# Selective state-space block with adaptive layer norm and linear attention

A Trainium2 kernel in raw Bass, and a series of changes to it. Each change is traced through the code, then its result is given.

The kernel runs eight batches of 256 tokens through a selective scan, then a linear attention stage with layer norms and a residual. Each batch is cut into U = 16 scan units: ScalarE writes decay factors into one half of the PSUM tensor `ring`, GpSimd writes the scan inputs into a slot of `hs`, VectorE scans in place and multiplies by C, and TensorE transposes and sums the states into `YT`. Every compute engine walks its own loop over `g`, with the steps for other batches placed between the units by `due`. Buffers are allocated by hand, and order between engines comes only from counted semaphores. SP loads the weights and inputs, sends the B and C rows through DRAM to all partitions and stores the result.

## The inputs

The reference program's inputs, by name, type and shape:

~~~text
x: float32 [8, 256, 256]
cond_2048: float32 [8, 512]
mask_BxSx1_fk1: float32 [8, 256, 1]
L0_cond_ln_g: float32 [256]
L0_cond_ln_b: float32 [256]
L0_cond_ada_w: float32 [768, 512]
L0_cond_ada_b: float32 [768]
L0_cond_in_proj_w: float32 [1024, 256]
L0_cond_conv_w: float32 [512, 4]
L0_cond_conv_b: float32 [512]
L0_cond_x_proj_w: float32 [96, 512]
L0_cond_dt_proj_w: float32 [512, 64]
L0_cond_dt_proj_b: float32 [512]
L0_cond_A_log: float32 [512, 16]
L0_cond_D_param: float32 [512]
L0_cond_out_proj_w: float32 [256, 512]
L1_cond_ln_w: float32 [256]
L1_cond_ln_b: float32 [256]
L1_cond_Wq: float32 [256, 256]
L1_cond_bq: float32 [256]
L1_cond_Wk: float32 [256, 256]
L1_cond_bk: float32 [256]
L1_cond_Wv: float32 [256, 256]
L1_cond_bv: float32 [256]
L1_cond_W_emb: float32 [512, 512]
L1_cond_b_emb: float32 [512]
L1_cond_ln2_w: float32 [256]
L1_cond_ln2_b: float32 [256]
L1_cond_W_out: float32 [256, 256]
L1_cond_b_out: float32 [256]
~~~

## The kernel

This version passes the check below. Parts that the changes do not touch are left out, as marked.

~~~python
from contextlib import ExitStack
import concourse.bass as bass
from concourse import mybir
F32 = mybir.dt.float32
BF16 = mybir.dt.bfloat16
ALU = mybir.AluOpType
ACT = mybir.ActivationFunctionType
AX = mybir.AxisListType
P = 128
NB, T, D, DI, N = 8, 256, 256, 512, 16
RANK, TAPS, HEADS = 64, 4, 8
DH = D // HEADS
KC = 512 // P
KD = D // P
DC = DI // P
TC = T // P
NQ = 4
UPC = N // NQ
U = DC * UPC
NU = NQ * T
EPS = 1e-5
BIG = 1e37
MASKED = 1e6
DBUF, XBUF = 5, 3
SPLIT = 65
ONES_ROW = RANK + 2 * N
COLS = {}
_at = 0
for _name, _n in (("A_log", DC * N), ("conv_w", DC * TAPS), ("conv_b", DC), ("D_par", DC), ("ln_g", KD),
                  ("ln_b", KD), ("ada_b", 2 * KD), ("emb_b", 2 * KD), ("ln1_w", KD), ("ln1_b", KD), ("ln2_w", KD),
                  ("ln2_b", KD), ("mask", NB * TC)):
    COLS[_name] = (_at, _at + _n)
    _at += _n
NPAR = _at
FIRST, LAST = -24, NB * U + 26
def due(g, slot):
    b, at = divmod(g - slot, U)
    return b if at == 0 and 0 <= b < NB else None
def build(nc, a, out):
    ctx = ExitStack()
    with ctx:
        def sb(name, shape):
            return ctx.enter_context(nc.sbuf_tensor(name, shape, F32))
        def sbb(name, shape):
            return ctx.enter_context(nc.sbuf_tensor(name, shape, BF16))
        def ps(name, shape):
            return ctx.enter_context(nc.psum_tensor(name, shape, F32))
        def sem(name):
            return ctx.enter_context(nc.semaphore(name))
        par = sb("par", [P, NPAR])
        ident = sb("ident", [P, P])
        blockmask = sb("blockmask", [P, P])
        cT = sb("cT", [P, KC, NB])
# ... lines 54 to 66 left out
        m1s, m1b = sb("m1s", [P, KD, NB]), sb("m1b", [P, KD, NB])
        Aneg = sb("Aneg", [P, DC * N])
        mhalf = sb("mhalf", [P, TC])
        xg = sb("xg", [P, XBUF, TC, D])
        st0, mv0 = sb("st0", [P, TC, 6]), sb("mv0", [P, TC, 2])
        ve0, rs0, nb0 = sb("ve0", [P, TC]), sb("rs0", [P, TC]), sb("nb0", [P, TC])
        xhat = sb("xhat", [P, TC, D])
        xnT = sb("xnT", [P, KD, T])
        u = sb("u", [P, 2, DC, T])
        zs = sb("zs", [P, 2, DC, T])
        xdbl = sb("xdbl", [ONES_ROW + 1, T])
        conv = sb("conv", [P, DC, T])
        vln = conv
        dt, dtu = sb("dt", [P, 2, DC, T]), sb("dtu", [P, 2, DC, T])
        BC = sb("BC", [P, 2, 2 * N, T])
        hs = sb("hs", [P, DBUF, NQ, T])
        yg = sb("yg", [P, DC, T])
        yt = sb("yt", [P, DC, TC, P])
        uD = sb("uD", [P, 2, T])
        x1 = sb("x1", [P, 2, TC, D])
        st1, mv1 = sb("st1", [P, TC, 6]), sb("mv1", [P, TC, 2])
        ve1, rs1, nb1 = sb("ve1", [P, TC]), sb("rs1", [P, TC]), sb("nb1", [P, TC])
        xh = sb("xh", [P, TC, D])
        xT = sb("xT", [P, KD, T])
        qmax, qsum, rq = sb("qmax", [P, TC, HEADS]), sb("qsum", [P, TC, HEADS]), sb("rq", [P, TC, HEADS])
        qe = sb("qe", [P, TC, D])
        kmax, ksum, rk = sb("kmax", [P, KD]), sb("ksum", [P, KD]), sb("rk", [P, KD])
        ke = sb("ke", [P, KD, T])
        vm = sb("vm", [P, TC, D])
        qT, kT = sb("qT", [P, KD, T]), sb("kT", [P, TC, D])
        att = sb("att", [P, KD, P])
        yq = qe
        st2, mv2 = sb("st2", [P, TC, 6]), sb("mv2", [P, TC, 2])
        ve2, rs2, nb2 = sb("ve2", [P, TC]), sb("rs2", [P, TC]), sb("nb2", [P, TC])
        fin = sb("fin", [P, TC, D])
        bc_dram = nc.dram_tensor("bc_rows", (2, 2 * N, T), F32, kind="Internal").ap()
        ring = ps("ring", [P, 2, NQ, T])
        YT = ps("YT", [P, TC, P])
        PX = ps("PX", [P, 2, T])
        PY = ps("PY", [P, 2, T])
        PZ = ps("PZ", [P, 2, T])
        split_f = BC[0:SPLIT, 0, 0:4 * D // T + NB, :].rearrange("p r t -> p (r t)")
        split_b = BC[0:SPLIT, 0, 16:32, :].rearrange("p r t -> p (r t)").bitcast(BF16)
        adaT = BC[:, 1, 0:3 * KC, :].rearrange("p (k s) e -> p k s e", k=KC)
        embT = BC[:, 1, 3 * KC:5 * KC, :].rearrange("p (k s) e -> p k s e", k=KC)
        s_ld_par = sem("ld_par")
        s_ld_ident = sem("ld_ident")
        s_ld_ada = sem("ld_ada")
        s_ld_emb = sem("ld_emb")
        s_ld_win2 = sem("ld_win2")
        s_ld_win = sem("ld_win")
        s_ld_small = sem("ld_small")
        s_ld_w = sem("ld_w")
        s_ld_post = sem("ld_post")
        s_pool_const = sem("pool_const")
        s_sc_ready = sem("sc_ready")
        s_aexp_ready = sem("aexp_ready")
        s_aneg_ready = sem("aneg_ready")
        s_mod_mm = sem("mod_mm")
        s_mod_ready = sem("mod_ready")
        s_emb_mm = sem("emb_mm")
        s_emb_ready = sem("emb_ready")
        s_m0_ready = sem("m0_ready")
        s_gate8_ready = sem("gate8_ready")
# ... lines 131 to 157 left out
        s_dbu_ready = sem("dbu_ready")
        s_scan_done = sem("scan_done")
        s_hc_ready = sem("hc_ready")
        s_y_acc = sem("y_acc")
        s_yt_ready = sem("yt_ready")
# ... lines 163 to 204 left out
        s_fin_ready = sem("fin_ready")
        x_loaded = [sem(f"x_loaded{i}") for i in range(XBUF)]
        bc_loaded = [[sem(f"bc_loaded{i}_{q}") for q in range(UPC)] for i in range(2)]
        s_out_stored = sem("out_stored")
        def pcol(name, lo=0, hi=None):
            s, e = COLS[name]
            return par[:, s + lo:(e if hi is None else s + hi)]
        def over_batches(col):
            return col.unsqueeze(2).to_broadcast([P, col.shape[1], NB])
        block = ctx.enter_context(nc.Block())
        @block.sync
        def _(sp):
            def load_x(b):
                if b >= XBUF:
                    sp.wait_ge(s_x1_ready, b - XBUF + 1)
                sp.dma_start(xg[:, b % XBUF], a["x"][b].rearrange("(c p) d -> p c d", p=P)).then_inc(
                    x_loaded[b % XBUF], 16)
            def broadcast_bc(b):
                if b >= 2:
                    sp.wait_ge(s_dbu_ready, U * (b - 1))
                    sp.wait_ge(s_hc_ready, U * (b - 1))
                if b == 0:
                    sp.wait_ge(s_rows_ready, 6)
                if b == 1:
                    sp.wait_ge(s_emb_mm, 2)
                sp.wait_ge(s_xdbl_ready, b + 1)
                sp.dma_start(bc_dram[b % 2], xdbl[RANK:RANK + 2 * N, :]).then_inc(s_bc_stored, 16)
                sp.wait_ge(s_bc_stored, 16 * (b + 1))
                for q in range(UPC):
                    sp.dma_start(BC[:, b % 2].rearrange("p (h n) t -> p h n t", h=2)[:, :, NQ * q:NQ * q + NQ],
                                 bc_dram[b % 2].rearrange("(h n) t -> h n t", h=2)[:, NQ * q:NQ * q + NQ].unsqueeze(
                                     0).to_broadcast([P, 2, NQ, T])).then_inc(bc_loaded[b % 2][q], 16)
            def store(b):
                sp.wait_ge(s_fin_ready, b + 1)
                sp.dma_start(out[b].rearrange("(c p) d -> p c d", p=P), fin[:, :, :]).then_inc(s_out_stored, 16)
            def load_seg(tile, src, seg, n, sem):
                sp.dma_start(tile, src[:, seg:seg + n].rearrange("(k p) e -> p k e", p=P)).then_inc(sem, 16)
            sp.dma_start(cT[:, :, :], a["cT"].rearrange("(k p) b -> p k b", p=P)).then_inc(s_ld_par, 16)
            sp.dma_start(par[:, :], a["par"]).then_inc(s_ld_par, 16)
            load_x(0)
            load_seg(adaT[:, :, 0], a["ada_wT"], 0, D, s_ld_ada)
            load_seg(adaT[:, :, 1], a["ada_wT"], D, D, s_ld_ada)
            sp.dma_start(ident[:, :], a["ident"]).then_inc(s_ld_ident, 16)
            load_seg(win[:, :, 0:DI], a["in_wT"], 0, DI, s_ld_win)
            load_seg(win[:, :, DI:2 * DI], a["in_wT"], DI, DI, s_ld_win2)
            sp.wait_ge(s_pool_const, 4)
            for p in range(0, SPLIT, 32):
                for i, w in enumerate(("bq", "bk", "bv", "b_out")):
                    sp.dma_start(split_f[p:p + 1, D * i:D * i + D], a[w].unsqueeze(0)).then_inc(s_ld_small, 16)
                sp.dma_start(split_f[p:p + 1, 4 * D:], a["mask_row"]).then_inc(s_ld_small, 16)
            sp.dma_start(wxp[:, :, :], a["xp_wT"].rearrange("(k p) e -> p k e", p=P)).then_inc(s_ld_w, 16)
            sp.dma_start(wdt[0:RANK, :], a["dt_wT"]).then_inc(s_ld_w, 16)
            sp.dma_start(wdt[ONES_ROW:ONES_ROW + 1, :], a["dt_b"].unsqueeze(0)).then_inc(s_ld_w, 16)
            load_x(1)
            sp.dma_start(gb8[:, :], a["ada_b"][2 * D:3 * D].unsqueeze(0).to_broadcast([NB, D])).then_inc(s_ld_emb, 16)
            load_seg(adaT[:, :, 2], a["ada_wT"], 2 * D, D, s_ld_emb)
            load_seg(embT[:, :, 0], a["W_emb"], 0, D, s_ld_emb)
            load_seg(embT[:, :, 1], a["W_emb"], D, D, s_ld_emb)
            broadcast_bc(0)
            sp.dma_start(wo[:, :, :], a["out_wT"].rearrange("(k p) e -> p k e", p=P)).then_inc(s_ld_post, 16)
            for i, w in enumerate(("Wq", "Wk", "Wv", "W_out")):
                sp.dma_start(wqkvo[:, i], a[w].rearrange("(k p) e -> p k e", p=P)).then_inc(s_ld_post, 16)
            sp.dma_start(blockmask[:, :], a["blockmask"]).then_inc(s_ld_post, 16)
            load_x(2)
            for b in range(1, NB + 3):
# ... lines 270 to 273 left out
                if b + 2 < NB:
                    load_x(b + 2)
            sp.wait_ge(s_out_stored, 16 * NB)
        @block.gpsimd
        def _(pool):
            nc.gpsimd.memset(split_f, 0.0).then_inc(s_pool_const, 1)
            pool.wait_ge(s_pool_const, 1)
            nc.gpsimd.memset(wdt[RANK:ONES_ROW, :], 0.0).then_inc(s_pool_const, 1)
            pool.wait_ge(s_pool_const, 2)
            nc.gpsimd.memset(xdbl[ONES_ROW:ONES_ROW + 1, :], 1.0).then_inc(s_pool_const, 1)
            pool.wait_ge(s_pool_const, 3)
            nc.gpsimd.memset(mhalf[:, :], -0.5).then_inc(s_pool_const, 1)
            pool.wait_ge(s_pool_const, 4)
            nc.gpsimd.memset(ones3[:, :], 1.0).then_inc(s_pool_const, 1)
            pool.wait_ge(s_pool_const, 5)
            nc.gpsimd.memset(bias3[:, :, :], 0.0).then_inc(s_pool_const, 1)
            pool.wait_ge(s_pool_const, 6)
            nc.gpsimd.memset(mask3[:, :], 0.0).then_inc(s_pool_const, 1)
            pool.wait_ge(s_pool_const, 7)
            def rstd(ready, b, mv, ve, rs, nb, ve_sem, rs_sem, nbp_sem):
                pool.wait_ge(ready, 2 * TC * (b + 1))
                nc.gpsimd.tensor_scalar(ve[:, :], mv[:, :, 1], EPS, None, ALU.add).then_inc(ve_sem, 1)
                pool.wait_ge(ve_sem, b + 1)
                nc.gpsimd.tensor_tensor(rs[:, :], ve[:, :], mhalf[:, :], ALU.pow).then_inc(rs_sem, 1)
                pool.wait_ge(rs_sem, 2 * b + 1)
                nc.gpsimd.tensor_tensor(nb[:, :], mv[:, :, 0], rs[:, :], ALU.mult).then_inc(nbp_sem, 1)
                pool.wait_ge(nbp_sem, b + 1)
                nc.gpsimd.tensor_scalar(nb[:, :], nb[:, :], -1.0, None, ALU.mult).then_inc(rs_sem, 1)
            def rstd0(b):
                if b >= 1:
                    pool.wait_ge(s_xhat_ready, TC * b)
                rstd(s_st0_ready, b, mv0, ve0, rs0, nb0, s_ve0_ready, s_rs0_ready, s_nbp0)
            def softplus_sum(b, h):
                pool.wait_ge(s_vln_ready, 2 * b + h + 1)
                half = slice(2 * h, 2 * h + 2)
                nc.gpsimd.tensor_tensor(dt[:, b % 2, half], dt[:, b % 2, half], vln[:, half], ALU.add).then_inc(
                    s_dt_sum, 1)
                pool.wait_ge(s_dt_sum, 2 * b + h + 1)
                nc.gpsimd.tensor_tensor(dtu[:, b % 2, half], dt[:, b % 2, half], u[:, b % 2, half],
                                        ALU.mult).then_inc(s_dtu_ready, 1)
                pool.wait_ge(s_dtu_ready, 2 * b + h + 1)
                nc.gpsimd.memset(dt[:, b % 2, half, 0:1], BIG).then_inc(s_dt_ready, 1)
            def softplus_0(b):
                softplus_sum(b, 0)
            def softplus_1(b):
                softplus_sum(b, 1)
            def inputs_of(b, i):
                g, dc, q = U * b + i, i // UPC, i % UPC
                if dc == 0:
                    pool.wait_ge(bc_loaded[b % 2][q], 16 * (b // 2 + 1))
                if g >= DBUF:
                    pool.wait_ge(s_y_acc, g - DBUF + 1)
                nc.gpsimd.tensor_tensor(
                    hs[:, g % DBUF], dtu[:, b % 2, dc, :].unsqueeze(1).to_broadcast([P, NQ, T]),
                    BC[:, b % 2, NQ * q:NQ * q + NQ, :], ALU.mult).then_inc(s_dbu_ready, 1)
            def residual(b):
                pool.wait_ge(s_gated, b + 1)
                nc.gpsimd.tensor_tensor(x1[:, b % 2], x1[:, b % 2], xg[:, b % XBUF], ALU.add).then_inc(s_x1_ready, 1)
            def rstd1(b):
                if b >= 1:
                    pool.wait_ge(s_xh_ready, TC * b)
                rstd(s_st1_ready, b, mv1, ve1, rs1, nb1, s_ve1_ready, s_rs1_ready, s_nbp1)
            def rstd2(b):
                if b >= 1:
                    pool.wait_ge(s_yh_ready, TC * b)
                rstd(s_st2_ready, b, mv2, ve2, rs2, nb2, s_ve2_ready, s_rs2_ready, s_nbp2)
            for g in range(FIRST, LAST):
                if 0 <= g < NB * U:
                    inputs_of(g // U, g % U)
# ... lines 343 to 348 left out
        def _(act):
            def setup():
                act.wait_ge(s_ld_par, 32)
                nc.scalar.activation(cT[:, :, :], cT[:, :, :], ACT.Silu).then_inc(s_sc_ready, 1)
                nc.scalar.activation(Aneg[:, :], pcol("A_log"), ACT.Exp).then_inc(s_aexp_ready, 1)
            def normalize(dst, src, rs, nb, ready):
                for c in range(TC):
                    nc.scalar.activation(dst[:, c, :], src[:, c, :], ACT.Identity, bias=nb[:, c:c + 1],
                                         scale=rs[:, c:c + 1]).then_inc(ready, 1)
            def normalize0(b):
                act.wait_ge(s_rs0_ready, 2 * b + 2)
                if b >= 1:
                    act.wait_ge(s_xT_mm, b)
                normalize(xhat, xg[:, b % XBUF], rs0, nb0, s_xhat_ready)
            def modulated(b):
                act.wait_ge(s_xT_mm, b + 1)
                if b == 0:
                    act.wait_ge(s_m0_ready, 2 * KD)
                for k in range(KD):
                    nc.scalar.activation(xnT[:, k, :], PX[:, k, :], ACT.Identity, bias=m0b[:, k, b:b + 1],
                                         scale=m0s[:, k, b:b + 1]).then_inc(s_xn_ready, 1)
            def conv_last_tap(b, h):
                act.wait_ge(s_xz_mm, 4 * b + h + 1)
                if b >= 1:
                    act.wait_ge(s_dt_sum, 2 * b)
                for e in range(2):
                    dc = 2 * h + e
                    nc.scalar.activation(conv[:, dc, :], PX[:, e, :], ACT.Identity, bias=pcol("conv_b", dc, dc + 1),
                                         scale=pcol("conv_w", TAPS * dc + 3, TAPS * dc + 4)).then_inc(s_conv0_ready, 1)
            def copy_z(b):
                act.wait_ge(s_xz_mm, 4 * b + 3)
                if b >= 2:
                    act.wait_ge(s_yg_ready, 2 * (b - 1))
                nc.scalar.activation(zs[:, b % 2, 0:2, :], PX[:, :, :], ACT.Copy).then_inc(s_z_ready, 1)
            def silu_z(b):
                act.wait_ge(s_z_ready, 3 * b + 1)
                nc.scalar.activation(zs[:, b % 2, 0:2, :], zs[:, b % 2, 0:2, :], ACT.Silu).then_inc(s_z_ready, 1)
                act.wait_ge(s_xz_mm, 4 * b + 4)
                nc.scalar.activation(zs[:, b % 2, 2:4, :], PX[:, :, :], ACT.Silu).then_inc(s_z_ready, 1)
            def silu_u(b):
                act.wait_ge(s_tap_done, 3 * DC * (b + 1))
                if b >= 2:
                    act.wait_ge(s_uD_ready, DC * (b - 1))
                nc.scalar.activation(u[:, b % 2], conv[:, :, :], ACT.Silu).then_inc(s_u_ready, 1)
            def copy_xdbl(b):
                act.wait_ge(s_xp_mm, b + 1)
                if b >= 1:
                    act.wait_ge(s_bc_stored, 16 * b)
                nc.scalar.activation(xdbl[0:ONES_ROW, :], PX[0:ONES_ROW, 0, :], ACT.Copy).then_inc(s_xdbl_ready, 1)
# ... lines 398 to 407 left out
                nc.scalar.activation(vln[:, half], vln[:, half], ACT.Exp, scale=-1.0).then_inc(s_vexp_ready, 1)
                act.wait_ge(s_vexp_ready, 2 * b + h + 1)
                nc.scalar.activation(vln[:, half], vln[:, half], ACT.Ln, bias=1.0).then_inc(s_vln_ready, 1)
            def skip_term(b, dc):
                if DC * b + dc >= 2:
                    act.wait_ge(s_uD_added, DC * b + dc - 1)
                nc.scalar.activation(uD[:, dc % 2, :], u[:, b % 2, dc, :], ACT.Copy,
                                     scale=pcol("D_par", dc, dc + 1)).then_inc(s_uD_ready, 1)
            def decays(b, i):
                g, dc, q = U * b + i, i // UPC, i % UPC
                if i % (U // 2) == 0:
                    act.wait_ge(s_dt_ready, 2 * b + i // (U // 2) + 1)
                if g == 0:
                    act.wait_ge(s_aneg_ready, 1)
                if g >= 2:
                    act.wait_ge(s_scan_done, g - 1)
                for j in range(NQ):
                    c = N * dc + NQ * q + j
                    ins = nc.scalar.activation(ring[:, g % 2, j, :], dt[:, b % 2, dc, :], ACT.Exp,
                                               scale=Aneg[:, c:c + 1])
                ins.then_inc(s_da_ready, 1)
            def normalize1(b):
                act.wait_ge(s_rs1_ready, 2 * b + 2)
                if b >= 1:
                    act.wait_ge(s_yT_mm, b)
                normalize(xh, x1[:, b % 2], rs1, nb1, s_xh_ready)
            def normalize2(b):
                act.wait_ge(s_rs2_ready, 2 * b + 2)
                act.wait_ge(s_x1T_mm, b + 1)
                normalize(xh, yq, rs2, nb2, s_yh_ready)
            def norm1(b):
                act.wait_ge(s_x1T_mm, b + 1)
                if b >= 1:
                    act.wait_ge(s_o_mm, b)
                for k in range(KD):
                    nc.scalar.activation(xT[:, k, :], PZ[:, k, :], ACT.Identity, bias=pcol("ln1_b", k, k + 1),
                                         scale=pcol("ln1_w", k, k + 1)).then_inc(s_xT_ready, 1)
            def exp_qk(b):
                act.wait_ge(s_qsub_ready, b + 1)
                nc.scalar.activation(qe[:, :, :], qe[:, :, :], ACT.Exp).then_inc(s_qe_ready, 1)
                act.wait_ge(s_kmax_ready, 2 * (b + 1))
                for k in range(KD):
                    nc.scalar.activation(ke[:, k, :], PZ[:, k, :], ACT.Exp, bias=kmax[:, k:k + 1],
                                         accum_out=ksum[:, k:k + 1]).then_inc(s_ke_ready, 1)
            def mask_v(b):
                act.wait_ge(s_v_mm, b + 1)
                for c in range(TC):
                    nc.scalar.activation(vm[:, c, :], PY[:, c, :], ACT.Copy,
                                         scale=pcol("mask", TC * b + c, TC * b + c + 1)).then_inc(s_v_ready, 1)
            def copy_qT(b):
                act.wait_ge(s_qT_mm, b + 1)
                nc.scalar.activation(qT[:, :, :], PZ[:, :, :], ACT.Copy).then_inc(s_qT_ready, 1)
            def copy_kT(b):
                act.wait_ge(s_kT_mm, b + 1)
                nc.scalar.activation(kT[:, :, :], PY[:, :, :], ACT.Copy).then_inc(s_kT_ready, 1)
            def silu_h(b):
                act.wait_ge(s_yT_mm, b + 1)
                act.wait_ge(s_emb_ready, 1 + 3 * KD)
                for k in range(KD):
                    nc.scalar.activation(xT[:, k, :], PZ[:, k, :], ACT.Silu, bias=m1b[:, k, b:b + 1],
                                         scale=m1s[:, k, b:b + 1]).then_inc(s_hT_ready, 1)
            def conv_last_tap_0(b):
                conv_last_tap(b, 0)
            def conv_last_tap_1(b):
                conv_last_tap(b, 1)
            def softplus_parts_0(b):
                softplus_parts(b, 0)
            def softplus_parts_1(b):
                softplus_parts(b, 1)
            def silus(b):
                if b < NB:
                    silu_z(b)
                    silu_u(b)
                if b >= 3:
                    silu_h(b - 3)
                nc.scalar.preload_act_table_set("natural_log_exp_and_others")
            setup()
            for g in range(FIRST, LAST):
                if 0 <= g < NB * U:
                    decays(g // U, g % U)
# ... lines 488 to 501 left out
        def _(dve):
            V = nc.vector
            def stats(b, src, st, mv, ready):
                for c in range(TC):
                    V.bn_stats(st[:, c, :], src[:, c, :]).then_inc(ready, 1)
                for c in range(TC):
                    dve.wait_ge(ready, 2 * TC * b + TC)
                    V.bn_aggr(mv[:, c, :], st[:, c, :]).then_inc(ready, 1)
            def stats0(b):
                dve.wait_ge(x_loaded[b % XBUF], 16 * (b // XBUF + 1))
                if b >= 1:
                    dve.wait_ge(s_ve0_ready, b)
                stats(b, xg[:, b % XBUF], st0, mv0, s_st0_ready)
            def conv_taps(b, h):
                dve.wait_ge(s_conv0_ready, DC * b + 2 * h + 2)
                for s in range(1, TAPS):
                    for e in range(2):
                        dc = 2 * h + e
                        if s > 1:
                            dve.wait_ge(s_tap_done, 3 * DC * b + 6 * h + 2 * (s - 2) + e + 1)
                        w = pcol("conv_w", TAPS * dc + 3 - s, TAPS * dc + 4 - s)
                        V.scalar_tensor_tensor(conv[:, dc, s:], PX[:, e, 0:T - s], w, conv[:, dc, s:], ALU.mult,
                                               ALU.add).then_inc(s_tap_done, 1)
            def scan_unit(b, i):
                g = U * b + i
                q = i % UPC
                dve.wait_ge(s_da_ready, g + 1)
                dve.wait_ge(s_dbu_ready, g + 1)
                states = hs[:, g % DBUF].rearrange("p n t -> p (n t)")
                V.tensor_tensor_scan(states, ring[:, g % 2].rearrange("p n t -> p (n t)"), states, 0.0, ALU.mult,
                                     ALU.add).then_inc(s_scan_done, 1)
                dve.wait_ge(s_scan_done, g + 1)
                if i < UPC:
                    dve.wait_ge(bc_loaded[b % 2][q], 16 * (b // 2 + 1))
                V.tensor_tensor(hs[:, g % DBUF], hs[:, g % DBUF], BC[:, b % 2, N + NQ * q:N + NQ * q + NQ, :],
                                ALU.mult).then_inc(s_hc_ready, 1)
            def copy_sums(b, dc):
                dve.wait_ge(s_y_acc, U * b + UPC * (dc + 1))
                if b >= 1:
                    dve.wait_ge(s_yback_mm, 2 * b)
                V.tensor_copy(yt[:, dc], YT[:, :, :]).then_inc(s_yt_ready, 1)
            def gate_y(b):
                for h, bank in ((0, PZ), (1, PY)):
                    dve.wait_ge(s_yback_mm, 2 * b + h + 1)
                    if b >= 1:
                        dve.wait_ge(s_out_mm, b)
                    V.tensor_tensor(yg[:, 2 * h:2 * h + 2, :], bank[:, :, :], zs[:, b % 2, 2 * h:2 * h + 2, :],
                                    ALU.mult).then_inc(s_yg_ready, 1)
            def gate_x(b):
                dve.wait_ge(s_out_mm, b + 1)
                if b == 0:
                    dve.wait_ge(s_gate_ready, 1)
                if b >= 2:
                    dve.wait_ge(s_fin_ready, b - 1)
                V.tensor_tensor(x1[:, b % 2], PY[:, :, :], gate[:, b, :].unsqueeze(1).to_broadcast([P, TC, D]),
                                ALU.mult).then_inc(s_gated, 1)
            def stats1(b):
                dve.wait_ge(s_x1_ready, b + 1)
                stats(b, x1[:, b % 2], st1, mv1, s_st1_ready)
            def max_qk(b):
# ... lines 562 to 568 left out
                V.tensor_tensor(qe[:, :, :].rearrange("p c (h e) -> p (c h) e", h=HEADS), heads,
                                qmax[:, :, :].rearrange("p c h -> p (c h)").unsqueeze(2).to_broadcast(
                                    [P, TC * HEADS, DH]), ALU.subtract).then_inc(s_qsub_ready, 1)
                dve.wait_ge(s_kmax_ready, 2 * b + 1)
                V.tensor_scalar(kmax[:, :], kmax[:, :], -1.0, None, ALU.mult).then_inc(s_kmax_ready, 1)
            def sums_qk(b):
                dve.wait_ge(s_qe_ready, b + 1)
                V.tensor_reduce(qsum[:, :, :].rearrange("p c h -> p (c h)"),
                                qe[:, :, :].rearrange("p c (h e) -> p (c h) e", h=HEADS), AX.X,
                                ALU.add).then_inc(s_qrec_step, 1)
                dve.wait_ge(s_ke_ready, KD * (b + 1))
                V.reciprocal(rk[:, :], ksum[:, :]).then_inc(s_krec_ready, 1)
                dve.wait_ge(s_qrec_step, 2 * b + 1)
                V.reciprocal(rq[:, :, :], qsum[:, :, :]).then_inc(s_qrec_step, 1)
            def head_blocks(b):
                dve.wait_ge(s_att_mm, b + 1)
                dve.wait_ge(s_krec_ready, b + 1)
                for k in range(KD):
                    V.scalar_tensor_tensor(att[:, k, :], PZ[:, 0, P * k:P * k + P], rk[:, k:k + 1], blockmask[:, :],
                                           ALU.mult, ALU.mult).then_inc(s_att_ready, 1)
            def normalize_q(b):
                dve.wait_ge(s_y_mm, b + 1)
                dve.wait_ge(s_qrec_step, 2 * b + 2)
                dve.wait_ge(s_qT_mm, b + 1)
                V.tensor_tensor(yq[:, :, :].rearrange("p c (h e) -> p (c h) e", h=HEADS),
                                PY[:, :, :].rearrange("p c (h e) -> p (c h) e", h=HEADS),
                                rq[:, :, :].rearrange("p c h -> p (c h)").unsqueeze(2).to_broadcast(
                                    [P, TC * HEADS, DH]), ALU.mult).then_inc(s_yq_ready, 1)
            def stats2(b):
                dve.wait_ge(s_yq_ready, b + 1)
                stats(b, yq, st2, mv2, s_st2_ready)
            def finish(b):
                dve.wait_ge(s_o_mm, b + 1)
                if b >= 1:
                    dve.wait_ge(s_out_stored, 16 * b)
                V.tensor_tensor(fin[:, :, :], PY[:, :, :], x1[:, b % 2], ALU.add).then_inc(s_fin_ready, 1)
            def setup():
                dve.wait_ge(s_aexp_ready, 1)
                V.tensor_scalar(Aneg[:, :], Aneg[:, :], -1.0, -1e-30, ALU.mult, ALU.min).then_inc(s_aneg_ready, 1)
                dve.wait_ge(s_mod_mm, 1)
                pm = PX[:, 0, 0:2 * KD * NB].rearrange("p (j b) -> p j b", b=NB)
                V.tensor_tensor(mods[:, 0:2 * KD, :], pm, over_batches(pcol("ada_b")), ALU.add).then_inc(s_mod_ready, 1)
                dve.wait_ge(s_mod_ready, 1)
                for k in range(KD):
                    for dst, w in ((m0s, "ln_g"), (m0b, "ln_b")):
                        V.tensor_scalar(dst[:, k, :], mods[:, KD + k, :], 1.0, pcol(w, k, k + 1), ALU.add,
                                        ALU.mult).then_inc(s_mod_ready, 1)
                dve.wait_ge(s_mod_ready, 1 + 2 * KD)
                for k in range(KD):
                    V.tensor_tensor(m0b[:, k, :], m0b[:, k, :], mods[:, k, :], ALU.add).then_inc(s_m0_ready, 2)
            def setup_emb():
# ... lines 620 to 623 left out
                V.tensor_tensor(mods[:, 2 * KD:4 * KD, :], pm, over_batches(pcol("emb_b")),
                                ALU.add).then_inc(s_emb_ready, 1)
                dve.wait_ge(s_emb_ready, 1)
                for k in range(KD):
                    for dst, w in ((m1s, "ln2_w"), (m1b, "ln2_b")):
                        V.tensor_scalar(dst[:, k, :], mods[:, 2 * KD + k, :], 1.0, pcol(w, k, k + 1), ALU.add,
                                        ALU.mult).then_inc(s_emb_ready, 1)
                dve.wait_ge(s_emb_ready, 1 + 2 * KD)
                for k in range(KD):
                    V.tensor_tensor(m1b[:, k, :], m1b[:, k, :], mods[:, 3 * KD + k, :], ALU.add).then_inc(s_emb_ready, 1)
                dve.wait_ge(s_gate_mm, 1)
                V.tensor_copy(gate[:, :, :], ring[:, :, :, :].rearrange("p r n t -> p (r n) t")).then_inc(s_gate_ready, 1)
            def setup_rows():
                count = [0]
                def step(ins):
                    count[0] += 1
                    ins.then_inc(s_split_step, 1)
                    dve.wait_ge(s_split_step, count[0])
# ... lines 642 to 654 left out
            def conv_taps_0(b):
                conv_taps(b, 0)
            def conv_taps_1(b):
                conv_taps(b, 1)
# ... lines 659 to 678 left out
        def _(pe):
            M = nc.tensor.matmul
            def transposes(dst, src):
                for k in range(2):
                    for c in range(2):
                        ins = nc.tensor.transpose(dst[:, k, P * c:P * c + P], src[:, c, P * k:P * k + P], ident[:, :])
                return ins
            def setup_mods(pm, w, lo):
                for j in range(2 * KD):
                    for k in range(KC):
                        ins = M(pm[:, j, :], w[:, k, lo + j // KD, P * (j % KD):P * (j % KD) + P], cT[:, k, :],
                                start=(k == 0), stop=(k == KC - 1))
                return ins
            def setup_ada():
                pe.wait_ge(s_sc_ready, 1)
                pe.wait_ge(s_ld_ada, 32)
                pm = PX[:, 0, 0:2 * KD * NB].rearrange("p (j b) -> p j b", b=NB)
                setup_mods(pm, adaT, 0).then_inc(s_mod_mm, 1)
            def setup_emb():
                pe.wait_ge(s_ld_emb, 64)
                for k in range(KC):
                    ins = M(PY[0:NB, 0, :], cT[:, k, :], adaT[:, k, 2], start=(k == 0), stop=(k == KC - 1))
                ins.then_inc(s_emb_mm, 1)
                pm = PZ[:, 0, 0:2 * KD * NB].rearrange("p (j b) -> p j b", b=NB)
                setup_mods(pm, embT, 0).then_inc(s_emb_mm, 1)
                pe.wait_ge(s_gate8_ready, 1)
                for b in range(NB):
                    ins = M(ring[:, b // NQ, b % NQ, :], ident[0:NB, b:b + 1].to_broadcast([NB, P]), gate8[:, :],
                            start=True, stop=True)
                ins.then_inc(s_gate_mm, 1)
            def transpose_x(b):
                pe.wait_ge(s_xhat_ready, TC * (b + 1))
                if b == 0:
                    pe.wait_ge(s_ld_ident, 16)
                    pe.wait_ge(s_mod_ready, 1)
                if b >= 1:
                    pe.wait_ge(s_vabs_ready, 2 * b)
                transposes(PX, xhat).then_inc(s_xT_mm, 1)
            def in_proj(b, h):
                if h == 0:
                    pe.wait_ge(s_xn_ready, KD * (b + 1))
                    if b == 0:
                        pe.wait_ge(s_ld_win, 16)
                elif h <= 2:
                    if b == 0 and h == 2:
                        pe.wait_ge(s_ld_win2, 16)
                    pe.wait_ge(s_tap_done, 3 * DC * b + 6 * h)
                else:
                    pe.wait_ge(s_z_ready, 3 * b + 1)
# ... lines 728 to 732 left out
            def x_proj(b):
                pe.wait_ge(s_z_ready, 3 * b + 3)
                pe.wait_ge(s_u_ready, b + 1)
                if b == 0:
                    pe.wait_ge(s_ld_w, 48)
                    pe.wait_ge(s_pool_const, 7)
                for k in range(DC):
                    ins = M(PX[0:RANK + 2 * N, 0, :], wxp[:, k, :], u[:, b % 2, k, :], start=(k == 0),
                            stop=(k == DC - 1))
                ins.then_inc(s_xp_mm, 1)
            def dt_proj(b, h):
                if h == 0:
                    pe.wait_ge(s_xdbl_ready, b + 1)
                else:
                    pe.wait_ge(s_vabs_ready, 2 * b + 1)
                for e in range(2):
                    lo = P * (2 * h + e)
                    ins = M(PX[:, e, :], wdt[:, lo:lo + P], xdbl[:, :], start=True, stop=True)
                ins.then_inc(s_dt_mm, 1)
            def sum_states(b, i):
                g, dc, q = U * b + i, i // UPC, i % UPC
                pe.wait_ge(s_hc_ready, g + 1)
                if q == 0:
                    pe.wait_ge(s_uD_ready, DC * b + dc + 1)
                    if DC * b + dc >= 1:
                        pe.wait_ge(s_yt_ready, DC * b + dc)
                    for c in range(TC):
                        ins = M(YT[:, c, :], uD[:, dc % 2, P * c:P * c + P], ident[:, :], is_transpose=True,
                                start=(c == 0), stop=False, skip_group_check=True)
                    ins.then_inc(s_uD_added, 1)
                for j in range(NQ):
                    for c in range(TC):
                        ins = M(YT[:, c, :], hs[:, g % DBUF, j, P * c:P * c + P], ident[:, :], is_transpose=True,
                                start=False, stop=(q == UPC - 1 and j == NQ - 1 and c == TC - 1),
                                skip_group_check=True)
                ins.then_inc(s_y_acc, 1)
            def transpose_back(b):
                pe.wait_ge(s_yt_ready, DC * (b + 1))
                if b == 0:
                    pe.wait_ge(s_gate8_ready, 1)
                    pe.wait_ge(s_emb_ready, 1)
                else:
                    pe.wait_ge(s_att_ready, KD * b)
                    pe.wait_ge(s_yq_ready, b)
                for h, bank in ((0, PZ), (1, PY)):
                    for e in range(2):
                        for c in range(TC):
                            ins = nc.tensor.transpose(bank[:, e, P * c:P * c + P], yt[:, 2 * h + e, c, :], ident[:, :])
                    ins.then_inc(s_yback_mm, 1)
            def out_proj(b):
                if b == 0:
                    pe.wait_ge(s_ld_post, 16 * 6)
                    pe.wait_ge(s_rows_ready, 6)
                pe.wait_ge(s_yg_ready, 2 * (b + 1))
                for c in range(TC):
                    for k in range(DC):
                        ins = M(PY[:, c, :], yg[:, k, P * c:P * c + P], wo[:, k, :], start=(k == 0),
                                stop=(k == DC - 1))
                ins.then_inc(s_out_mm, 1)
            def transpose_x1(b):
                pe.wait_ge(s_xh_ready, TC * (b + 1))
                pe.wait_ge(s_yg_ready, 2 * b + 1)
                if b >= 1:
                    pe.wait_ge(s_hT_ready, KD * b)
                transposes(PZ, xh).then_inc(s_x1T_mm, 1)
            def rows(dst, w):
                M(dst[:, :, :], ones3[:, 0:P], bias3[:, w, :].unsqueeze(1).to_broadcast([SPLIT, TC, D]), start=True,
                  stop=False, skip_group_check=True)
                for c in range(TC):
                    for k in range(KD):
                        ins = M(dst[:, c, :], xT[:, k, P * c:P * c + P], wqkvo[:, w, k, :], start=False,
                                stop=(k == KD - 1), skip_group_check=True)
                return ins
            def q_and_k(b):
# ... lines 807 to 817 left out
            def v_rows(b):
                pe.wait_ge(s_qsub_ready, b + 1)
                rows(PY, 2).then_inc(s_v_mm, 1)
            def transpose_qk(b):
                pe.wait_ge(s_qe_ready, b + 1)
                pe.wait_ge(s_ke_ready, KD * (b + 1))
                transposes(PZ, qe).then_inc(s_qT_mm, 1)
                pe.wait_ge(s_v_ready, TC * (b + 1))
                transposes(PY, ke).then_inc(s_kT_mm, 1)
            def k_times_v(b):
                pe.wait_ge(s_kT_ready, b + 1)
                pe.wait_ge(s_qT_ready, b + 1)
                for h in range(KD):
                    for c in range(TC):
                        ins = M(PZ[:, 0, P * h:P * h + P], kT[:, c, P * h:P * h + P], vm[:, c, P * h:P * h + P],
                                start=(c == 0), stop=(c == TC - 1))
                ins.then_inc(s_att_mm, 1)
            def q_times_att(b):
                pe.wait_ge(s_att_ready, KD * (b + 1))
                for c in range(TC):
                    for h in range(KD):
                        ins = M(PY[:, c, P * h:P * h + P], qT[:, h, P * c:P * c + P], att[:, h, :], start=True,
                                stop=True)
                ins.then_inc(s_y_mm, 1)
            def transpose_y(b):
                pe.wait_ge(s_yh_ready, TC * (b + 1))
                pe.wait_ge(s_yg_ready, 2 * min(b + 2, NB) - 1)
                transposes(PZ, xh).then_inc(s_yT_mm, 1)
            def output(b):
                pe.wait_ge(s_hT_ready, KD * (b + 1))
                pe.wait_ge(s_gated, min(b + 2, NB))
                rows(PY, 3).then_inc(s_o_mm, 1)
            def in_proj_0(b):
                in_proj(b, 0)
            def in_proj_1(b):
                in_proj(b, 1)
            def in_proj_2(b):
                in_proj(b, 2)
            def in_proj_3(b):
                in_proj(b, 3)
            def dt_proj_0(b):
                dt_proj(b, 0)
            def dt_proj_1(b):
                dt_proj(b, 1)
# ... lines 862 to 875 left out
def kernel(x, cond_2048, mask_BxSx1_fk1, L0_cond_ln_g, L0_cond_ln_b, L0_cond_ada_w, L0_cond_ada_b, L0_cond_in_proj_w,
# ... lines 877 to 883 left out
    def cols(v):
        v = np.asarray(v)
        v = v.reshape(v.shape[0] // P, P, -1)
        return v.transpose(1, 0, 2).reshape(P, -1)
# ... lines 888 to 904 left out
    aps = {k: nc.dram_tensor(f"in_{k}", v.shape, mybir.dt.from_np(v.dtype), kind="ExternalInput").ap()
           for k, v in arrays.items()}
    out = nc.dram_tensor("out", (NB, T, D), F32, kind="ExternalOutput").ap()
# ... lines 908 to 911 left out
~~~

## The check

Each version is built for the chip and then run in the instruction-level simulator with its race detector on. The run must end, and the outputs must be finite and agree with the reference within bounds. A version can fail by a data race (a PSUM bank conflict among them), a semaphore race, a deadlock, NaN or inf, wrong values, a read of memory that it has not written, or a refusal by the build. The simulator fills memory that was never written with NaN and refuses most reads of bytes that still belong to an earlier tile.

## Change 1, to the kernel above

~~~diff
--- before.py
+++ after.py
@@ -420,7 +420,7 @@
                 if g == 0:
                     act.wait_ge(s_aneg_ready, 1)
                 if g >= 2:
-                    act.wait_ge(s_scan_done, g - 1)
+                    act.wait_ge(s_hc_ready, g - 1)
                 for j in range(NQ):
                     c = N * dc + NQ * q + j
                     ins = nc.scalar.activation(ring[:, g % 2, j, :], dt[:, b % 2, dc, :], ACT.Exp,
~~~

The change makes `decays` wait on `s_hc_ready` instead of `s_scan_done`, at the same count `g - 1`, before it rewrites `ring[:, g % 2]`. Two things are to be checked: whether `s_hc_ready` at `g - 1` implies that the scan of unit `g - 2` has finished with that half of `ring`, and whether the multiply in `scan_unit` that raises it never depends on a later `decays`.

`scan_unit` issues the scan with `.then_inc(s_scan_done, 1)`, then `dve.wait_ge(s_scan_done, g + 1)`, then the multiply with `.then_inc(s_hc_ready, 1)`. Units 0 to g - 2 make g - 1 multiplies, so `s_hc_ready` reaches `g - 1` with the multiply of unit g - 2. That multiply was held until its own scan had raised `s_scan_done` to g - 1. The scan reads `ring[:, g % 2]`, while the multiply reads `hs` and `BC`. At the new count the half of `ring` is therefore free.

Unit g - 2 scans once `s_da_ready` and `s_dbu_ready` stand at g - 1, which `decays` and `inputs_of` of that same unit supply. With DBUF = 5 the input waits for `s_y_acc` at g - 6. Between scan and multiply stand only the scan's own count and, for `i < UPC`, `bc_loaded[b % 2][q]` at `16 * (b // 2 + 1)`. `inputs_of` awaited that same count for `dc == 0` before raising `s_dbu_ready`. The multiply thus follows its scan with no further demand, and none of these waits needs `decays` of unit g.

Verdict: it passes the check.

Result: the version passed the check.

## Change 2, on top of change 1

~~~diff
--- before.py
+++ after.py
@@ -21,7 +21,7 @@
 EPS = 1e-5
 BIG = 1e37
 MASKED = 1e6
-DBUF, XBUF = 5, 3
+DBUF, HBUF, XBUF = 3, 2, 3
 SPLIT = 65
 ONES_ROW = RANK + 2 * N
 COLS = {}
@@ -32,7 +32,7 @@
     COLS[_name] = (_at, _at + _n)
     _at += _n
 NPAR = _at
-FIRST, LAST = -24, NB * U + 26
+FIRST, LAST = -24, NB * U + 24
 def due(g, slot):
     b, at = divmod(g - slot, U)
     return b if at == 0 and 0 <= b < NB else None
@@ -79,7 +79,8 @@
         vln = conv
         dt, dtu = sb("dt", [P, 2, DC, T]), sb("dtu", [P, 2, DC, T])
         BC = sb("BC", [P, 2, 2 * N, T])
-        hs = sb("hs", [P, DBUF, NQ, T])
+        dBu = sb("dBu", [P, DBUF, NQ, T])
+        hC = sb("hC", [P, HBUF, NQ, T])
         yg = sb("yg", [P, DC, T])
         yt = sb("yt", [P, DC, TC, P])
         uD = sb("uD", [P, 2, T])
@@ -110,7 +111,6 @@
         adaT = BC[:, 1, 0:3 * KC, :].rearrange("p (k s) e -> p k s e", k=KC)
         embT = BC[:, 1, 3 * KC:5 * KC, :].rearrange("p (k s) e -> p k s e", k=KC)
         s_ld_par = sem("ld_par")
-        s_ld_ident = sem("ld_ident")
         s_ld_ada = sem("ld_ada")
         s_ld_emb = sem("ld_emb")
         s_ld_win2 = sem("ld_win2")
@@ -244,7 +244,7 @@
             load_x(0)
             load_seg(adaT[:, :, 0], a["ada_wT"], 0, D, s_ld_ada)
             load_seg(adaT[:, :, 1], a["ada_wT"], D, D, s_ld_ada)
-            sp.dma_start(ident[:, :], a["ident"]).then_inc(s_ld_ident, 16)
+            sp.dma_start(ident[:, :], a["ident"]).then_inc(s_ld_par, 16)
             load_seg(win[:, :, 0:DI], a["in_wT"], 0, DI, s_ld_win)
             load_seg(win[:, :, DI:2 * DI], a["in_wT"], DI, DI, s_ld_win2)
             sp.wait_ge(s_pool_const, 4)
@@ -322,9 +322,9 @@
                 if dc == 0:
                     pool.wait_ge(bc_loaded[b % 2][q], 16 * (b // 2 + 1))
                 if g >= DBUF:
-                    pool.wait_ge(s_y_acc, g - DBUF + 1)
+                    pool.wait_ge(s_scan_done, g - DBUF + 1)
                 nc.gpsimd.tensor_tensor(
-                    hs[:, g % DBUF], dtu[:, b % 2, dc, :].unsqueeze(1).to_broadcast([P, NQ, T]),
+                    dBu[:, g % DBUF], dtu[:, b % 2, dc, :].unsqueeze(1).to_broadcast([P, NQ, T]),
                     BC[:, b % 2, NQ * q:NQ * q + NQ, :], ALU.mult).then_inc(s_dbu_ready, 1)
             def residual(b):
                 pool.wait_ge(s_gated, b + 1)
@@ -462,7 +462,7 @@
                 nc.scalar.activation(kT[:, :, :], PY[:, :, :], ACT.Copy).then_inc(s_kT_ready, 1)
             def silu_h(b):
                 act.wait_ge(s_yT_mm, b + 1)
-                act.wait_ge(s_emb_ready, 1 + 3 * KD)
+                act.wait_ge(s_emb_ready, 2 + 6 * KD)
                 for k in range(KD):
                     nc.scalar.activation(xT[:, k, :], PZ[:, k, :], ACT.Silu, bias=m1b[:, k, b:b + 1],
                                          scale=m1s[:, k, b:b + 1]).then_inc(s_hT_ready, 1)
@@ -527,13 +527,15 @@
                 q = i % UPC
                 dve.wait_ge(s_da_ready, g + 1)
                 dve.wait_ge(s_dbu_ready, g + 1)
-                states = hs[:, g % DBUF].rearrange("p n t -> p (n t)")
-                V.tensor_tensor_scan(states, ring[:, g % 2].rearrange("p n t -> p (n t)"), states, 0.0, ALU.mult,
+                states = ring[:, g % 2].rearrange("p n t -> p (n t)")
+                V.tensor_tensor_scan(states, states, dBu[:, g % DBUF].rearrange("p n t -> p (n t)"), 0.0, ALU.mult,
                                      ALU.add).then_inc(s_scan_done, 1)
                 dve.wait_ge(s_scan_done, g + 1)
                 if i < UPC:
                     dve.wait_ge(bc_loaded[b % 2][q], 16 * (b // 2 + 1))
-                V.tensor_tensor(hs[:, g % DBUF], hs[:, g % DBUF], BC[:, b % 2, N + NQ * q:N + NQ * q + NQ, :],
+                if g >= HBUF:
+                    dve.wait_ge(s_y_acc, g - HBUF + 1)
+                V.tensor_tensor(hC[:, g % HBUF], ring[:, g % 2], BC[:, b % 2, N + NQ * q:N + NQ * q + NQ, :],
                                 ALU.mult).then_inc(s_hc_ready, 1)
             def copy_sums(b, dc):
                 dve.wait_ge(s_y_acc, U * b + UPC * (dc + 1))
@@ -709,7 +711,7 @@
             def transpose_x(b):
                 pe.wait_ge(s_xhat_ready, TC * (b + 1))
                 if b == 0:
-                    pe.wait_ge(s_ld_ident, 16)
+                    pe.wait_ge(s_ld_par, 48)
                     pe.wait_ge(s_mod_ready, 1)
                 if b >= 1:
                     pe.wait_ge(s_vabs_ready, 2 * b)
@@ -762,7 +764,7 @@
                     ins.then_inc(s_uD_added, 1)
                 for j in range(NQ):
                     for c in range(TC):
-                        ins = M(YT[:, c, :], hs[:, g % DBUF, j, P * c:P * c + P], ident[:, :], is_transpose=True,
+                        ins = M(YT[:, c, :], hC[:, g % HBUF, j, P * c:P * c + P], ident[:, :], is_transpose=True,
                                 start=False, stop=(q == UPC - 1 and j == NQ - 1 and c == TC - 1),
                                 skip_group_check=True)
                 ins.then_inc(s_y_acc, 1)
~~~

The change splits `hs` into `dBu` and `hC`, scans in place in `ring`, lowers `LAST`, moves the `ident` load to `s_ld_par` and raises the `s_emb_ready` count in `silu_h`. Two things are to be checked: whether every wait on `s_ld_par` guarantees that the loads it stands for have landed, and whether the increments of `s_emb_ready` reach `2 + 6 * KD`.

SP issues the loads of `cT` and `par`, each adding 16 to `s_ld_par`, then `load_x(0)`, two `adaT` segments and `ident`, which now also adds 16 to `s_ld_par`. No `wait_ge` stands between them, so all three can be in flight together and the total is 48. The wait of TensorE for 48 needs every increment and covers `ident`. ScalarE's `act.wait_ge(s_ld_par, 32)` needs only 32 of the 48. The Trainium skill, in "DMA: Bandwidth & Descriptors", says that each of up to 16 engines adds 1 as its own share lands. Eight engines done with all three loads give 24 and eight done with `cT` alone give 8: the sum is 32 with half of `par` missing. The Exp of `pcol("A_log")` may then read bytes that have not landed, on the chip too.

`setup_emb` adds 1, then 2 * KD = 4, then KD = 2 to `s_emb_ready`. That is 7 against 14, so `silu_h` would starve. It is met second, since ScalarE runs `setup()` before its loop and `silu_h` only inside `silus`.

Verdict: it fails with a semaphore race.

Result: the version failed with a semaphore race.

~~~text
SemaphoreRace: Activation (I-817) waits for semaphore $100 ld_par >= 32, which can be met by SP (I-52) (incremented it to 16), SP (I-53) (incremented it to 32) and also by SP (I-53) (incremented it to 32), SP (I-57) (incremented it to 48): on hardware the wait may pass after either.
~~~

## Change 3, on top of change 1

~~~diff
--- before.py
+++ after.py
@@ -21,7 +21,7 @@
 EPS = 1e-5
 BIG = 1e37
 MASKED = 1e6
-DBUF, XBUF = 5, 3
+DBUF, HBUF, XBUF = 3, 2, 3
 SPLIT = 65
 ONES_ROW = RANK + 2 * N
 COLS = {}
@@ -32,7 +32,7 @@
     COLS[_name] = (_at, _at + _n)
     _at += _n
 NPAR = _at
-FIRST, LAST = -24, NB * U + 26
+FIRST, LAST = -24, NB * U + 24
 def due(g, slot):
     b, at = divmod(g - slot, U)
     return b if at == 0 and 0 <= b < NB else None
@@ -79,7 +79,8 @@
         vln = conv
         dt, dtu = sb("dt", [P, 2, DC, T]), sb("dtu", [P, 2, DC, T])
         BC = sb("BC", [P, 2, 2 * N, T])
-        hs = sb("hs", [P, DBUF, NQ, T])
+        dBu = sb("dBu", [P, DBUF, NQ, T])
+        hC = sb("hC", [P, HBUF, NQ, T])
         yg = sb("yg", [P, DC, T])
         yt = sb("yt", [P, DC, TC, P])
         uD = sb("uD", [P, 2, T])
@@ -322,9 +323,9 @@
                 if dc == 0:
                     pool.wait_ge(bc_loaded[b % 2][q], 16 * (b // 2 + 1))
                 if g >= DBUF:
-                    pool.wait_ge(s_y_acc, g - DBUF + 1)
+                    pool.wait_ge(s_scan_done, g - DBUF + 1)
                 nc.gpsimd.tensor_tensor(
-                    hs[:, g % DBUF], dtu[:, b % 2, dc, :].unsqueeze(1).to_broadcast([P, NQ, T]),
+                    dBu[:, g % DBUF], dtu[:, b % 2, dc, :].unsqueeze(1).to_broadcast([P, NQ, T]),
                     BC[:, b % 2, NQ * q:NQ * q + NQ, :], ALU.mult).then_inc(s_dbu_ready, 1)
             def residual(b):
                 pool.wait_ge(s_gated, b + 1)
@@ -462,7 +463,7 @@
                 nc.scalar.activation(kT[:, :, :], PY[:, :, :], ACT.Copy).then_inc(s_kT_ready, 1)
             def silu_h(b):
                 act.wait_ge(s_yT_mm, b + 1)
-                act.wait_ge(s_emb_ready, 1 + 3 * KD)
+                act.wait_ge(s_emb_ready, 2 + 6 * KD)
                 for k in range(KD):
                     nc.scalar.activation(xT[:, k, :], PZ[:, k, :], ACT.Silu, bias=m1b[:, k, b:b + 1],
                                          scale=m1s[:, k, b:b + 1]).then_inc(s_hT_ready, 1)
@@ -527,13 +528,15 @@
                 q = i % UPC
                 dve.wait_ge(s_da_ready, g + 1)
                 dve.wait_ge(s_dbu_ready, g + 1)
-                states = hs[:, g % DBUF].rearrange("p n t -> p (n t)")
-                V.tensor_tensor_scan(states, ring[:, g % 2].rearrange("p n t -> p (n t)"), states, 0.0, ALU.mult,
+                states = ring[:, g % 2].rearrange("p n t -> p (n t)")
+                V.tensor_tensor_scan(states, states, dBu[:, g % DBUF].rearrange("p n t -> p (n t)"), 0.0, ALU.mult,
                                      ALU.add).then_inc(s_scan_done, 1)
                 dve.wait_ge(s_scan_done, g + 1)
                 if i < UPC:
                     dve.wait_ge(bc_loaded[b % 2][q], 16 * (b // 2 + 1))
-                V.tensor_tensor(hs[:, g % DBUF], hs[:, g % DBUF], BC[:, b % 2, N + NQ * q:N + NQ * q + NQ, :],
+                if g >= HBUF:
+                    dve.wait_ge(s_y_acc, g - HBUF + 1)
+                V.tensor_tensor(hC[:, g % HBUF], ring[:, g % 2], BC[:, b % 2, N + NQ * q:N + NQ * q + NQ, :],
                                 ALU.mult).then_inc(s_hc_ready, 1)
             def copy_sums(b, dc):
                 dve.wait_ge(s_y_acc, U * b + UPC * (dc + 1))
@@ -762,7 +765,7 @@
                     ins.then_inc(s_uD_added, 1)
                 for j in range(NQ):
                     for c in range(TC):
-                        ins = M(YT[:, c, :], hs[:, g % DBUF, j, P * c:P * c + P], ident[:, :], is_transpose=True,
+                        ins = M(YT[:, c, :], hC[:, g % HBUF, j, P * c:P * c + P], ident[:, :], is_transpose=True,
                                 start=False, stop=(q == UPC - 1 and j == NQ - 1 and c == TC - 1),
                                 skip_group_check=True)
                 ins.then_inc(s_y_acc, 1)
~~~

The change splits `hs` into `dBu` and `hC`, keeps the scanned states in `ring`, lowers `LAST` by two, and raises the count that `silu_h` awaits on `s_emb_ready`. Two things are to be checked: whether the loop up to `LAST` still issues every step of the last batch, and whether the increments of `s_emb_ready` add up to at least `2 + 6 * KD`.

`LAST` falls from 154 to 152, so exactly the iterations g = 152 and 153 vanish. Anything they issued would be missed only at the tail. `silu_h(0)` is called by `silus(3)`, right after `silu_u(3)`, whose `s_u_ready` leads through `x_proj(3)`, `copy_xdbl(3)` and `dt_proj(3, 0)` to the decays of unit 48. It therefore comes long before that tail.

In `setup_emb` the add into `mods` raises `s_emb_ready` by 1, the `V.tensor_scalar` pairs by 2 * KD = 4 and the adds into `m1b` by KD = 2. The waits there, at 1 and at `1 + 2 * KD` = 5, follow this count, which ends at 7. `silu_h(0)` now asks for `2 + 6 * KD` = 14.

ScalarE's queue is strict FIFO (the Trainium skill, "PSUM — Partial Sum Buffer"), so everything behind this wait stops. `copy_xdbl(3)` never raises `s_xdbl_ready` to 4, and SP waits in `broadcast_bc(3)`. Without further `s_da_ready`, `scan_unit` stops; without `s_scan_done`, `inputs_of` stops. Seven increments are spent and none of the stopped engines supplies the other seven: deadlock.

Verdict: it deadlocks.

Result: the version deadlocked.

~~~text
DeadlockException: Deadlock detected!
simulate(): machine quiescent with 12 timeline(s) still parked — deadlock:
  Core 0: ACT is stuck at I-1224 (Activation, kernel.py:468): emb_ready (Sem116) is 7 and must be >= 14. Everything found on this core that adds to it has run; DVE I-2214 (TensorTensor, kernel.py:636) is the last in program order.
  Core 0: PL is stuck at I-400 (TensorTensor, kernel.py:327): scan_done (Sem147) is 40 and must be >= 41. DVE I-2640 (TensorScalarPtr, kernel.py:532) would add 1, but comes 1 instruction after I-2639, where DVE is stuck; 87 more instructions would add to it.
  Core 0: SP is stuck at I-123 (DMACopy, kernel.py:232): xdbl_ready (Sem135) is 3 and must be >= 4. ACT I-1249 (Activation, kernel.py:398) would add 1, but comes 20 instructions after I-1224, where ACT is stuck; 4 more instructions would add to it.
[cut]
~~~
